# A change to a kernel

A Trainium2 kernel in Tile. Each change is traced through the code before it is run; then its result is given, and at the end why.

## The inputs

From the reference program:

~~~python
kernel_name = 'mk_adj_preln_d4_adj_64_70db6f'
~~~

The reference program's inputs, by name, type and shape:

~~~text
x: float32 [4096, 64]
adj: float32 [4096, 4096]
L0_gnn_intent_embeds: float32 [4096, 32]
L0_gnn_W_sp: float32 [6, 64, 32]
L0_gnn_a_sp: float32 [6, 64]
L0_gnn_W_int: float32 [2, 64, 32]
L0_gnn_a_int: float32 [2, 64]
L0_gnn_W_out: float32 [256, 64]
L0_gnn_a_out: float32 [128]
L1_gnn_r: float32 [1]
L1_gnn_w_att: float32 [128, 1]
L1_gnn_b_att: float32 [1]
L2_gnn_W: float32 [128, 64]
L2_gnn_b: float32 [64]
L3_gnn_weight: float32 [64, 64]
L3_gnn_bias: float32 [64]
~~~

## The kernel

This version passes the check below. Parts that the changes do not touch are left out, as marked.

~~~python
import math
from contextlib import ExitStack, contextmanager
import concourse.bass as bass
import concourse.tile as tile
from concourse import bass_isa, mybir
from concourse.masks import make_identity
from concourse._compat import with_exitstack
F32 = mybir.dt.float32
BF16 = mybir.dt.bfloat16
F16 = mybir.dt.float16
F8 = mybir.dt.float8e4
I32 = mybir.dt.int32
# ... lines 13 to 17 left out
AX = mybir.AxisListType
# ... lines 19 to 21 left out
P = 128
N = 4096
NB = N // P
D = 64
G = 512
# ... lines 27 to 30 left out
ALPHA = 0.2
# ... lines 32 to 47 left out
NS = HW // G
HB = NB // 2
EDGE = 56.0
EDGES4 = 0x38383838
SHIFT_Z = 40.0
# ... lines 53 to 60 stand in the diff
    tc: tile.TileContext,
    x_in: bass.AP,
    adjT: bass.AP,
    intentT: bass.AP,
    W_sp: bass.AP,
# ... lines 66 to 78 left out
):
    nc = tc.nc
    NH, F, O = W_sp.shape[0] + W_int.shape[0], W_sp.shape[1], W_sp.shape[2]
    HS = W_sp.shape[0]
# ... lines 83 to 89 left out
    npool = ctx.enter_context(tc.tile_pool(name="nodes", bufs=1))
    spool = ctx.enter_context(tc.tile_pool(name="small", bufs=2))
# ... lines 92 to 103 left out
    x = npool.tile([P, NB, D], F32, name="x")
    nc.sync.dma_start(x, x_in.rearrange("(b p) f -> p b f", p=P))
    h = npool.tile([P, NB, D], F32, name="h")
# ... lines 107 to 117 left out
    def small(name, width=NB):
        return spool.tile([P, width], F32, name=name, tag=name)
    def layernorm_relu():
        with tc.tile_pool(name="ln", bufs=1) as wide:
            layernorm_relu_in(wide)
    def layernorm_relu_in(wide):
        mean = small("ln_mean")
        nc.vector.tensor_reduce(mean, x, AX.X, ALU.add)
        nc.vector.tensor_scalar(mean, mean, 1.0 / D, None, ALU.mult)
        nc.vector.tensor_tensor(h, x, over(mean, D), ALU.subtract)
# ... lines 128 to 130 left out
        nc.vector.tensor_reduce(var, sq, AX.X, ALU.add)
        nc.scalar.activation(var, var, AF.Sqrt, bias=eps_t, scale=1.0 / D)
# ... lines 133 to 135 left out
    def transpose_to(dst, src, cols, pool, engine_copy):
        ps = pool.tile([P, G], F32, name="tr", tag="misc")
        for b, s in enumerate(src):
            nc.tensor.transpose(ps[:cols, b * P : (b + 1) * P], s, ident)
        engine_copy(dst, ps[:cols, : len(src) * P])
    def row_of(cols, pool):
        ps = pool.tile([P, G], F32, name="row", tag="misc")
        for b in range(GB):
            dg = spool.tile([P, P], F32, name="diag", tag="diag")
# ... lines 145 to 149 left out
    def by_node(acc, width, pool, ps_pool):
        st = pool.tile([width, G], F32, name="sums", tag="sums", bufs=2)
        nc.scalar.copy(st, acc)
# ... lines 153 to 158 left out
    def col_max(values, width, name):
        m = small(name + "_p", width)
        nc.vector.tensor_reduce(m, values.rearrange("p b h -> p h b"), AX.X, ALU.max)
# ... lines 162 to 164 left out
    def attend(work, out_of, at, q, heads, wrow, z, Y):
        m = work.tile([P, JT, G], F32, name="mask", tag="mask")
        nc.vector.tensor_scalar(m, at, 0.0, None, ALU.is_gt)
        for t in range(JT):
            j = q * JT + t
            for hd in range(heads):
                rl = work.tile([P, G], F32, name="rl", tag="rl", bufs=4)
                nc.scalar.activation(
                    rl, wrow[:, hd, :], AF.Relu, bias=neg1_t, scale=z[:, j, hd : hd + 1]
# ... lines 174 to 206 left out
        nc.scalar.activation(dst, t, AF.Exp, scale=1.0 - ALPHA)
    with ExitStack() as l0:
# ... lines 209 to 229 left out
        with ExitStack() as ha:
            hp = ha.enter_context(tc.tile_pool(name="heads", bufs=1))
            work = ha.enter_context(tc.tile_pool(name="hwork", bufs=2))
            ps_acc = ha.enter_context(tc.tile_pool(name="ps_acc", bufs=6, space=PSUM))
# ... lines 234 to 326 left out
                    ps_acc.tile([P, G], F32, name=f"acc{k}", tag="acc") for k in range(NH // 2)
# ... lines 328 to 382 left out
        with ExitStack() as oa:
            hp = oa.enter_context(tc.tile_pool(name="outatt", bufs=1))
            work = oa.enter_context(tc.tile_pool(name="owork", bufs=2))
            ps_acc = oa.enter_context(tc.tile_pool(name="ps_oacc", bufs=2, space=PSUM))
# ... lines 387 to 404 left out
            for g in range(NG):
                wrow = work.tile([P, 1, G], F32, name="wrowo", tag="wrowo")
                row_weights(wrow[:, 0, :], row_of(o1[:, g * GB : (g + 1) * GB], ps), cmax)
                acc = ps_acc.tile([D1, G], F32, name="oacc", tag="acc")
# ... lines 409 to 416 left out
    with ExitStack() as l1:
        lp = l1.enter_context(tc.tile_pool(name="l1", bufs=1))
        wide = l1.enter_context(tc.tile_pool(name="l1wide", bufs=2))
        work = l1.enter_context(tc.tile_pool(name="l1work", bufs=3))
        ps_acc = l1.enter_context(tc.tile_pool(name="ps_vacc", bufs=2, space=PSUM))
# ... lines 422 to 472 left out
        nc.scalar.activation(la, zn, AF.Ln, bias=one_t, scale=1.0)
# ... lines 474 to 488 left out
        for dst, scale, fill in (
            (XA, 1.0, lambda t: (nc.vector.memset(t[:, :, D], 1.0),
                                 nc.vector.tensor_copy(t[:, :, D + 1], a))),
            (LDn, m2c, lambda t: (nc.vector.memset(t[:, :, D], 1.0),
                                  nc.vector.tensor_scalar(t[:, :, D + 1], a, c2, None, ALU.mult))),
            (LDs, -2.0, lambda t: (nc.vector.tensor_copy(t[:, :, D], a),
# ... lines 495 to 511 left out
        with tc.issue_after(both.ins):
            for g in range(NG):
# ... lines 514 to 516 left out
                acc = ps_acc.tile([D1, G], F32, name="vacc", tag="vacc")
# ... lines 518 to 595 left out
        t = wide.tile([P, NB, D], F32, name="hn", tag="wide")
# ... lines 597 to 605 left out
    with ExitStack() as l2:
        lp = l2.enter_context(tc.tile_pool(name="l2", bufs=1))
        work = l2.enter_context(tc.tile_pool(name="l2work", bufs=2))
        ps_acc = l2.enter_context(tc.tile_pool(name="ps_nacc", bufs=2, space=PSUM))
# ... lines 610 to 617 left out
        for g in range(NG):
            acc = ps_acc.tile([D1, G], F32, name="nacc", tag="nacc")
            for q in range(NQ):
                at = load_adj(g, q)
                for t in range(JT):
                    j = q * JT + t
                    nc.tensor.matmul(
                        acc, lhsT=H1[:, j, :], rhs=at[:, t, :], start=(j == 0), stop=(j == NB - 1)
# ... lines 626 to 637 left out
            pz = ps.tile([P, GB, D], F32, name="pz", tag="misc")
# ... lines 639 to 658 left out
    with ExitStack() as l3:
        lp = l3.enter_context(tc.tile_pool(name="l3", bufs=1))
        work = l3.enter_context(tc.tile_pool(name="l3work", bufs=3))
        ps_acc = l3.enter_context(tc.tile_pool(name="ps_sacc", bufs=2, space=PSUM))
# ... lines 663 to 678 left out
        after = lp.tile([P, P], BF16, name="after")
# ... lines 680 to 685 left out
        for g in range(NG):
            hT = work.tile([D, G], F32, name="hT3", tag="hT3")
            transpose_to(
                hT, [h[:, b, :] for b in range(g * GB, (g + 1) * GB)], D, ps, nc.scalar.copy
            )
            pz = ps.tile([P, GB, D], F32, name="psup", tag="misc")
            for b in range(GB):
                nc.tensor.matmul(
                    pz[:, b, :], lhsT=hT[:, b * P : (b + 1) * P], rhs=w3, start=True, stop=True
                )
            nc.vector.tensor_copy(sup[:, g * GB : (g + 1) * GB, :], pz)
        for g in range(NG):
            acc = ps_acc.tile([D, G], F32, name="sacc", tag="sacc")
            later = None
            for q in reversed(range(NQ)):
# ... lines 701 to 703 left out
                for t in reversed(range(JT)):
                    j = q * JT + t
                    pv = ps_cnt.tile([P, G], F32, name="pv", tag="pv")
                    nc.tensor.matmul(
                        pv, lhsT=after, rhs=m[:, t, :], start=True, stop=(later is None)
                    )
                    if later is not None:
                        nc.tensor.matmul(pv, lhsT=ones16, rhs=later, start=False, stop=True)
                    if j > 0:
                        now = work.tile([P, G], BF16, name="later", tag="later")
                        if later is None:
                            nc.gpsimd.tensor_copy(now, m[:, t, :])
                        else:
                            nc.gpsimd.tensor_tensor(now, later, m[:, t, :], ALU.add)
                        later = now
                    e = work.tile([P, G], F32, name="e3", tag="e3")
                    nc.scalar.activation(e, pv, AF.Identity, bias=bias_e, scale=-ONE_EXP)
                    w = work.tile([P, G], I32, name="w3b", tag="w3b")
                    nc.vector.scalar_tensor_tensor(
                        w, e, (127.5 - MAX_NEIGH) * ONE_EXP, e, ALU.is_gt, ALU.mult
                    )
                    nc.tensor.matmul(
                        acc,
# ... lines 727 to 732 left out
            nc.vector.tensor_tensor(
                og,
                by_node(acc, D, work, ps),
# ... lines 736 to 763 left out
):
    nc = tc.nc
    NH, F, O = W_sp.shape[0] + W_int.shape[0], W_sp.shape[1], W_sp.shape[2]
    HS = W_sp.shape[0]
# ... lines 768 to 777 left out
    npool = ctx.enter_context(tc.tile_pool(name="nodes", bufs=1))
    spool = ctx.enter_context(tc.tile_pool(name="small", bufs=2))
    dram = ctx.enter_context(tc.tile_pool(name="scratch", bufs=1, space=DRAM))
# ... lines 781 to 786 left out
    def const(value, name):
        t = consts[:, len(const_names) : len(const_names) + 1]
        const_names.append(name)
# ... lines 790 to 796 left out
    up_t = const(SHIFT_Z, "up_t")
    dn_t = const(-SHIFT_Z, "dn_t")
    x = npool.tile([P, NB, D], F32, name="x")
    halves = [slice(b, b + NB // 2) for b in range(0, NB, NB // 2)]
    def load_x(form="(b p) f -> p b f"):
        for bs in halves:
# ... lines 803 to 809 stand in the diff
            t,
            adjT[q * JT * P : (q + 1) * JT * P, g * G : (g + 1) * G].rearrange(
                "(t p) i -> p t i", p=P
            ),
# ... lines 814 to 817 left out
    def count_odd(pool, c):
        raw = pool.tile([P, HW], F32, name="raw", tag="raw", bufs=2)
        nc.sync.dma_start(raw, adjT[c % NB * P : (c % NB + 1) * P, c // NB * HW : (c // NB + 1) * HW])
        nc.vector.scalar_tensor_tensor(
            raw, raw, 0.0, raw, ALU.is_gt, ALU.not_equal, accum_out=bad[:, c : c + 1]
        )
    todo = iter(range(2 * NB))
    def small(name, width=NB):
        return spool.tile([P, width], F32, name=name, tag=name)
    def layernorm_relu(pool=None, tag="wide"):
        with ExitStack() as ln:
            wide = pool or ln.enter_context(tc.tile_pool(name="ln", bufs=1))
            for bs in halves:
                nb = bs.stop - bs.start
                hb = h[:, bs]
                mean = small("ln_mean", nb)
                nc.vector.tensor_reduce(mean, x[:, bs], AX.X, ALU.add)
                nc.vector.tensor_scalar(mean, mean, 1.0 / D, None, ALU.mult)
                nc.vector.tensor_tensor(hb, x[:, bs], over(mean, D), ALU.subtract)
# ... lines 837 to 839 left out
                nc.vector.tensor_reduce(var, sq, AX.X, ALU.add)
                nc.scalar.activation(var, var, AF.Sqrt, bias=eps_t, scale=1.0 / D)
# ... lines 842 to 844 left out
    def transpose_to(dst, src, cols, pool, engine_copy):
        ps = pool.tile([P, G], F32, name="tr", tag="misc")
        for b, s in enumerate(src):
            nc.tensor.transpose(ps[:cols, b * P : (b + 1) * P], s, ident)
        engine_copy(dst, ps[:cols, : len(src) * P])
    def row_of(cols, pool):
        ps = pool.tile([P, G], F32, name="row", tag="misc")
        for b in range(GB):
            dg = spool.tile([P, P], F32, name="diag", tag="diag")
# ... lines 854 to 858 left out
    def by_node(acc, width, pool, ps_pool):
        st = pool.tile([width, G], F32, name="sums", tag="sums", bufs=2)
        nc.scalar.copy(st, acc)
# ... lines 862 to 867 left out
    def col_max(values, width, name):
        m = small(name + "_p", width)
        nc.vector.tensor_reduce(m, values.rearrange("p b h -> p h b"), AX.X, ALU.max)
# ... lines 871 to 873 left out
    with ExitStack() as l0:
# ... lines 875 to 884 left out
        def out_weights():
            for s in range(2):
                pw = spool.tile([P, NC2, D], F32, name="pw", tag="pw")
# ... lines 888 to 893 left out
                nc.vector.tensor_reduce(rho[:, :, D + s], pw, AX.X, ALU.add)
        def feature_loads(hp):
# ... lines 896 to 900 left out
            nc.sync.dma_start(
                rh[0:F, 0 : HS * O].rearrange("f (h o) -> f h o", o=O),
                W_sp.rearrange("h f o -> f h o"),
            )
            nc.sync.dma_start(
                rh[0:F, HS * O : HO].rearrange("f (h o) -> f h o", o=O),
                W_int.rearrange("h f o -> f h o"),
            )
            ab = hp.tile([F, HS, 2 * O], F32, name="ab")
            for i in range(HI):
                for s in range(2):
                    c0 = HO + s * NH + HS + i
# ... lines 913 to 915 left out
            nc.sync.dma_start(
                ab.rearrange("f h o -> f (h o)"),
                a_sp.rearrange("h o -> (h o)").unsqueeze(0).to_broadcast([F, HS * 2 * O]),
            )
            transfers_after(rh[0:1, HS * O - 8 : HS * O + 8])
# ... lines 921 to 949 left out
        noedge_d = [
            [dram.tile([P, JT, HW], U8, name=f"noedge{q}_{hf}") for hf in range(2)]
# ... lines 952 to 955 left out
        def edges_of(q, hf):
            return adjT[q * JT * P : (q + 1) * JT * P, hf * HW : (hf + 1) * HW].rearrange(
# ... lines 958 to 969 left out
        def split16(hi, lo, src, tmp):
            nc.scalar.copy(hi, src)
            nc.vector.tensor_tensor(tmp, src, hi, ALU.subtract)
            nc.scalar.activation(lo, tmp, AF.Copy, scale=LO)
        def splitb(parts, src, tmp):
            nc.scalar.copy(parts[0], src)
            nc.vector.tensor_tensor(tmp, src, parts[0], ALU.subtract)
            nc.scalar.copy(parts[1], tmp)
            nc.vector.tensor_tensor(parts[2], tmp, parts[1], ALU.subtract)
        def col_maxs(m, n, name):
            full = lp.tile([P, n], F32, name=name)
            nc.gpsimd.partition_all_reduce(full, m, P, RMAX)
            return full
        done_at = []
        @contextmanager
        def behind(*marks):
            with ExitStack() as e:
                for i in marks:
                    e.enter_context(tc.issue_after(i))
                yield
        @contextmanager
        def in_order():
            traced = nc.cur_bb.bb.instructions
            mark = traced[-1]
            yield
            start = next(k for k in reversed(range(len(traced))) if traced[k] is mark) + 1
# ... lines 996 to 1008 left out
        def staggered(*streams):
            live, left = [], list(streams)
            while live or left:
                if left:
                    live.append(left.pop(0))
                live = [g for g in live if next(g, g) is not g]
        def split_edges(pool, srow, negs, edges, n, step=DVE_STEP, others=True, bufs=2):
# ... lines 1016 to 1018 left out
            for i in range(2):
                if (n + i) % step == step - 1:
                    nc.vector.tensor_scalar(
                        st[:, i, :].bitcast(U8), srow, negs[:, i : i + 1], EDGE, ALU.is_gt, ALU.mult
                    )
                else:
                    at.append(
                        nc.scalar.activation(
                            st[:, i, :], srow, AF.Sign, bias=negs[:, i : i + 1], scale=-1.0
                        )
                    )
            B = pool.tile([P, 2, w], U8, name="B", tag="B", bufs=bufs)
            at.append(
                nc.vector.tensor_tensor(
                    B.bitcast(I32), st.bitcast(I32), edges.bitcast(I32), ALU.bitwise_and
# ... lines 1034 to 1036 left out
            if not others:
                return B.bitcast(F8), None
            C = pool.tile([P, 2, w], U8, name="C", tag="C", bufs=2)
            nc.vector.tensor_tensor(C.bitcast(I32), B.bitcast(I32), edges.bitcast(I32), ALU.bitwise_xor)
            return B.bitcast(F8), C.bitcast(F8)
        MB = 4 * O
# ... lines 1043 to 1046 left out
        nt = lp.tile([P, NB, NH], F32, name="nt")
        wn = lp.tile([P, NB, NH], F32, name="wn")
        YD = lp.tile([P, NB, 4, NH], BF16, name="YD")
        Mh = lp.tile([P, NH], F32, name="Mh")
        meanq = lp.tile([P, NH, 2, O], F16, name="meanq")
        nc.gpsimd.memset(YD, 0.0)
        srow_d = dram.tile([NH, N], F32, name="srow_d")
        YB_d = dram.tile([NH, P, NB * MB], BF16, name="YB_d")
        YC_d = dram.tile([NH, P, NB * 2 * O], F16, name="YC_d")
        fz = lp.tile([P, 2, NB, NH], F32, name="fz")
        fd = lp.tile([P, NB, NH, 6], BF16, name="fd")
        Z_d = dram.tile([NB // 4, P, (NH - 1) * 4 * O], F32, name="Z_d")
        vpool = ea.enter_context(tc.tile_pool(name="values", bufs=2))
        epool = ea.enter_context(tc.tile_pool(name="signs", bufs=2))
        by_g = h.rearrange("p b d -> p (b d)").rearrange("p (s i) -> p s i", i=G)
        x_flat = x.rearrange("p b d -> p (b d)")
        def value_tiles():
            return (
                vpool.tile([P, NB, MB], BF16, name="ybh", tag="ybh"),
                vpool.tile([P, NB, 2 * O], F16, name="ych", tag="ych"),
            )
        def denominators(hd, yb):
            nc.gpsimd.memset(yb[:, :, 3 * O + 6 :], 0.0)
            nc.vector.tensor_copy(yb[:, :, 3 * O : 3 * O + 6], fd[:, :, hd, :])
# ... lines 1071 to 1089 stand in the diff
            yield from value_part(hd, yb, yc, slice(0, NB), src, 0, pz)
            yield from value_part(hd, yb, yc, slice(0, NB), src, 1, src)
        def factor_parts(i, fs):
            nc.vector.tensor_scalar(fs, fz[:, i], VAL, None, ALU.mult)
            yield 1
            parts = [fd[:, :, :, 3 * i + c] for c in range(3)]
            for c in range(2):
                nc.scalar.copy(parts[c], fs)
                yield 1
                nc.vector.tensor_tensor(fs if c == 0 else parts[2], fs, parts[c], ALU.subtract)
                yield 1
        with ExitStack() as pa:
            hp = pa.enter_context(tc.tile_pool(name="prep", bufs=1))
# ... lines 1103 to 1111 left out
            nc.vector.tensor_reduce(Mh, pm.rearrange("p (h o) -> p h o", o=O), AX.X, ALU.max)
            nc.scalar.activation(Mh, Mh, AF.Sqrt, scale=1.03 * D)
# ... lines 1114 to 1139 left out
            rows = spool.tile([P, 1], F32, name="rows")
            nc.vector.tensor_reduce(
                rows, ident.rearrange("p (q c) -> p q c", q=NS)[:, :, 0], AX.X, ALU.add
            )
            fsum = spool.tile([F, 1], F32, name="fsum")
            frep = spool.tile([F, P], F32, name="frep")
            srow0 = vpool.tile([P, HW], F32, name="srow", tag="srow")
            now = value_tiles()
            with in_order():
                nc.vector.tensor_reduce(fsum, FT[0:F, :], AX.X, ALU.add)
                for b0 in range(0, NB, 8):
# ... lines 1151 to 1160 left out
                    nc.scalar.copy(z0[:, b0 : b0 + 8], pw[:, :, 2 * NH :])
                tt = st16[:, :, NH:]
                tm = spool.tile([P, NH], F32, name="tm")
                nc.vector.tensor_reduce(tm, tt.rearrange("p b h -> p h b"), AX.X, ALU.max)
                cm = col_maxs(tm, NH, "cmax")
                transfers_after(cm[0:1, 0:1], *(first_half(q) for q in range(NQ // 2, NQ)))
                cm = cm.unsqueeze(1).to_broadcast([P, NB, NH])
                nc.vector.tensor_scalar(nt, tt, -1.0, None, ALU.mult)
                nc.vector.tensor_scalar(frep, fsum.to_broadcast([F, P]), 1.0 / N, None, ALU.mult)
# ... lines 1170 to 1176 stand in the diff
                    nc.tensor.matmul(
                        pr, lhsT=srep, rhs=FT[:, g * G : (g + 1) * G], start=True, stop=True
                    )
                    (nc.vector.tensor_copy if g % 2 else nc.scalar.copy)(
                        srow0[:, g * G : (g + 1) * G], pr
                    )
                pzs = [work.tile([P, NB // 2, O], F32, name="pz", tag="pz") for _ in halves]
                fss = [work.tile([P, NB, NH], F32, name="fs", tag="fs") for _ in range(2)]
                staggered(
                    value_part(0, *now, halves[0], z0[:, halves[0]], 0, pzs[0]),
                    factor_parts(0, fss[0]),
                    factor_parts(1, fss[1]),
                    value_part(0, *now, halves[0], z0[:, halves[0]], 1, z0[:, halves[0]]),
                )
                denominators(0, now[0])
                staggered(
                    value_part(0, *now, halves[1], z0[:, halves[1]], 0, pzs[1]),
                    value_part(0, *now, halves[1], z0[:, halves[1]], 1, z0[:, halves[1]]),
                )
# ... lines 1196 to 1202 stand in the diff
                    for q in range(4):
                        g = k * 4 + q
                        nc.tensor.matmul(
                            pr[q * O : (q + 1) * O, :],
                            lhsT=rs,
# ... lines 1208 to 1210 left out
                        )
                    nc.scalar.copy(sr[:, k, :], pr)
                pss = ps.tile([P, HO], F32, name="pss", tag="misc")
                nc.tensor.matmul(pss, lhsT=frep, rhs=rhq, start=True, stop=True)
                mean = work.tile([P, NH, O], F32, name="mean", bufs=1)
# ... lines 1216 to 1222 stand in the diff
                    sr[q * O : q * O + NH],
                )
        with ExitStack() as ha:
            hp = ha.enter_context(tc.tile_pool(name="heads", bufs=2))
            work = ha.enter_context(tc.tile_pool(name="hwork", bufs=1))
            ps_acc2 = ha.enter_context(tc.tile_pool(name="ps_acc2", bufs=1, space=PSUM))
            ps = ha.enter_context(tc.tile_pool(name="ps_misc", bufs=2, space=PSUM))
            ps_acc = ha.enter_context(tc.tile_pool(name="ps_acc", bufs=1, space=PSUM))
            def other_products(k):
# ... lines 1232 to 1234 left out
                for b in range(0, 4, 2):
# ... lines 1236 to 1245 left out
                    (nc.vector.tensor_copy if b else nc.scalar.copy)(
# ... lines 1247 to 1254 left out
            for hf in range(2):
                if hf == 1:
                    mres = []
                    for q in range(NQ):
                        m = mpool.tile([P, JT, HW], U8, name="mres", tag="mres")
                        nc.sync.dma_start(m, mask_d[q][1])
                        mres.append(m)
                fme = work.tile([P, NH, HB], F32, name="fme", tag="fme")
                emh = work.tile([P, HB], F32, name="emh", tag="emh")
                em4 = work.tile([P, G], F16, name="em4", tag="em4")
                for hd in range(NH):
                    first = hd == 0
                    srow = srow0
                    if hf or hd:
                        srow = vpool.tile([P, HW], F32, name="srow", tag="srow")
                        nc.sync.dma_start(
                            srow,
                            srow_d[hd : hd + 1, hf * HW : (hf + 1) * HW].to_broadcast([P, HW]),
                        )
                    yb, yc = now
                    ybd, ycd = (
                        d.rearrange("h p (b c) -> h p b c", b=NB) for d in (YB_d, YC_d)
                    )
                    coming = iter(())
                    if hf == 0:
                        nc.sync.dma_start(ybd[hd], yb)
                        nc.sync.dma_start(ycd[hd], yc)
                    if hf == 0 and hd + 1 < NH:
                        zt = free[hd % 2]
                        if not first:
                            load_products(zt, hd + 1)
                        now = value_tiles()
                        coming = value_steps(hd + 1, *now, zt, free[2])
                    elif hf == 0 or hd + 1 < NH:
# ... lines 1289 to 1309 stand in the diff
                                acc[k * O : (k + 1) * O, :],
                                lhsT=values,
                                rhs=moving(k),
                                start=start,
                                stop=stop,
                            )
                        return ins.ins
                    if first:
                        dm = ps.tile([P, G], F32, name="dm", tag="misc")
# ... lines 1319 to 1325 stand in the diff
                            srow,
# ... lines 1327 to 1365 stand in the diff
                                    )
                            if first:
                                with behind(sums):
                                    add_up(
# ... lines 1370 to 1377 left out
                        if hf == 0 and hd > 0 and j0 % (NB // 2) == 8 and later:
                            transfers_after(B.bitcast(U8)[0:1, 0, 0:4], *later.pop(0))
                        if hf == 0 and first and j0 // 2 < NB // 4:
                            with behind(sums, *done_at):
                                other_products(j0 // 2)
                        if hf == 0 and first and j0 == NB // 2:
                            load_products(zt, hd + 1)
                        if j0 >= (NB // 2 + 4 if first else NB // 2 - 4):
# ... lines 1386 to 1388 left out
                        if j0 == 2 and pending:
                            pending()
                            pending = None
                    if first:
                        dsum = by_g[:, 3]
                        nc.scalar.copy(dsum, dm)
# ... lines 1395 to 1406 left out
                                fme[:, :, k * GB : (k + 1) * GB].rearrange("p h b -> p b h"),
                                pf[:, :, k, :],
                            )
                        nc.vector.tensor_scalar(emh, fme[:, 0, :], 0.0, VAL, ALU.is_equal, ALU.mult)
# ... lines 1411 to 1432 stand in the diff
                        nm = work.tile([P, HB, O], F32, name="nm", tag="nm")
                        rd = work.tile([P, HB], F32, name="rd", tag="rd", bufs=2)
                        def by_block(s):
                            pt = ps.tile([P, GB, NS, O], F32, name="pt", tag="misc")
                            for b in range(GB):
                                nc.tensor.transpose(
                                    pt[:, b].rearrange("p k o -> p (k o)"),
                                    ev[:, s, b * P : (b + 1) * P],
# ... lines 1441 to 1449 left out
                        nc.vector.tensor_reduce(grouped(rd), pt[:, :, :, 0:3], AX.X, ALU.add)
                        nc.vector.tensor_reduce(grouped(rd2), pt[:, :, :, 3:6], AX.X, ALU.add)
                        nc.vector.tensor_tensor(rd, rd, wh, ALU.mult)
                        nc.vector.tensor_tensor(rd, rd, rd2, ALU.subtract)
# ... lines 1454 to 1467 left out
                        nc.scalar.activation(ng, nm, AF.Relu, scale=-1.0)
                        nc.scalar.activation(ng, ng, AF.Exp, scale=-1.0)
# ... lines 1470 to 1475 left out
                        for bq in range(NS):
                            hT = by_g[:, 3]
                            transpose_to(
                                hT, [num[:, bq * GB + b, :] for b in range(GB)], P, ps, nc.scalar.copy
# ... lines 1480 to 1489 left out
                            ws = who[:, hf * HB + bq * GB : hf * HB + (bq + 1) * GB, :]
# ... lines 1491 to 1499 left out
        NK = HO2 // G
        OB = HO2 // P
        with ExitStack() as ob:
            hp = ob.enter_context(tc.tile_pool(name="outatt", bufs=1))
            work = ob.enter_context(tc.tile_pool(name="owork", bufs=2))
            ps_acc = ob.enter_context(tc.tile_pool(name="ps_oacc", bufs=7, space=PSUM))
            ps = ob.enter_context(tc.tile_pool(name="ps_omisc", bufs=1, space=PSUM))
            tm = spool.tile([P, 1], F32, name="otm")
            nc.vector.tensor_reduce(tm, who[:, :, D + 1], AX.X, ALU.max)
            omax = col_maxs(tm, 1, "omax")
# ... lines 1510 to 1512 left out
            nc.scalar.copy(ro, pr)
# ... lines 1514 to 1521 left out
            nc.scalar.activation(wno, wno, AF.Exp, scale=1.0 - ALPHA, bias=dn_t)
            td = hp.tile([P, NB], F32, name="td")
            nc.vector.tensor_scalar(td, who[:, :, D + 1], omax, None, ALU.subtract)
            fz = hp.tile([P, 2, NB], F32, name="fzo")
            nc.scalar.activation(fz[:, 0], td, AF.Exp, bias=up_t)
            nc.scalar.activation(fz[:, 1], td, AF.Exp, scale=ALPHA)
            MO = 3 * D + 6
            YB = hp.tile([P, NB, MO], BF16, name="YBo")
            YC = hp.tile([P, NB, 2, D], F16, name="YCo")
            YDo = hp.tile([P, NB, O], BF16, name="YDo")
            nc.vector.memset(YDo, 0.0)
            for i in range(2):
                fs = work.tile([P, NB], F32, name="fso", tag="fso")
                nc.vector.tensor_scalar(fs, fz[:, i], VAL, None, ALU.mult)
                splitb([YB[:, :, 3 * D + 3 * i + c] for c in range(3)], fs, fs)
            nc.vector.tensor_copy(YDo[:, :, 0:3], YB[:, :, 3 * D + 3 :])
            mm = spool.tile([P, 2], F32, name="mm")
            nc.vector.tensor_reduce(mm[:, 0:1], who[:, :, 0:D], AX.XY, ALU.max)
            nc.vector.tensor_reduce(mm[:, 1:2], who[:, :, 0:D], AX.XY, ALU.min)
            nc.vector.tensor_scalar(mm[:, 1:2], mm[:, 1:2], -1.0, None, ALU.mult)
            m1 = spool.tile([P, 1], F32, name="m1")
            nc.vector.tensor_reduce(m1, mm, AX.X, ALU.max)
            Mo = col_maxs(m1, 1, "Mo")
# ... lines 1545 to 1554 left out
            mean = hp.tile([P, D], F32, name="omean")
# ... lines 1556 to 1562 left out
            OG = 8
            for b0 in range(0, NB, OG):
                bs = slice(b0, b0 + OG)
                for i in range(2):
                    fq = work.tile([P, OG], F32, name="fq", tag="fq")
                    nc.vector.tensor_scalar(fq, fz[:, i, bs], Qo, None, ALU.mult)
                    pz = work.tile([P, OG, D], F32, name="pzo", tag="pzo")
# ... lines 1570 to 1594 left out
            for u in range(4):
                us = slice(u * HO2, (u + 1) * HO2)
                hs = slice((u % 2) * HO2, (u % 2 + 1) * HO2)
                acc1, acc2, accC = (
# ... lines 1599 to 1602 left out
                for q in range(NQ):
# ... lines 1604 to 1612 left out
                    for t in range(JT):
                        j = q * JT + t
                        fl = dict(start=(j == 0), stop=(j == NB - 1))
# ... lines 1616 to 1619 left out
                        B, C = Bs[:, t % 2], Cs[:, t % 2]
# ... lines 1621 to 1670 left out
                for i, acc in enumerate(acc1 + acc2 + accC):
                    ev = work.tile([P, G], F32, name="evo", tag="evo", bufs=6)
# ... lines 1673 to 1675 left out
                for k in range(NK):
                    nm = work.tile([P, GB, D], F32, name="nmo", tag="nmo")
                    pn = ps.tile([P, GB, D + 2], F32, name="pno", tag="misc")
                    for b in range(GB):
                        bs = slice(b * P, (b + 1) * P)
# ... lines 1681 to 1751 left out
    with tc.tile_pool(name="l1wide", bufs=2) as wide:
# ... lines 1753 to 1763 left out
        nc.scalar.activation(la, zn, AF.Ln, bias=one_t, scale=1.0)
        nc.scalar.activation(lb, zn, AF.Ln, bias=one_t, scale=-1.0)
# ... lines 1766 to 1803 left out
    def pairs_fast(es, VQ):
# ... lines 1805 to 1817 left out
        with ExitStack() as ss:
            wide = ss.enter_context(tc.tile_pool(name="pfwide", bufs=2))
            ps = ss.enter_context(tc.tile_pool(name="ps_pf", bufs=4, space=PSUM))
            parts = wide.tile([P, 3, NB], F32, name="parts")
# ... lines 1822 to 1865 left out
        with ExitStack() as ss:
# ... lines 1867 to 1936 left out
            def sums(batch):
# ... lines 1938 to 1986 left out
        with tc.tile_pool(name="ps_vt", bufs=2, space=PSUM) as ps:
            for g in range(NG):
# ... lines 1989 to 1992 left out
                bs = slice(g * GB, (g + 1) * GB)
# ... lines 1994 to 2027 left out
        t = wide.tile([P, NB, D], F32, name="hn", tag="wide")
# ... lines 2029 to 2038 left out
    def layers_fast(es):
        HO2 = N // 4
        NK = HO2 // G
# ... lines 2042 to 2053 left out
        with ExitStack() as l2:
            lp = l2.enter_context(tc.tile_pool(name="l2f", bufs=1))
            work = l2.enter_context(tc.tile_pool(name="l2fwork", bufs=2))
            ps_acc = l2.enter_context(tc.tile_pool(name="ps_nacc", bufs=5, space=PSUM))
# ... lines 2058 to 2066 left out
            OG = 8
            for b0 in range(0, NB, OG):
                bs = slice(b0, b0 + OG)
# ... lines 2070 to 2074 left out
            for hf in range(2):
# ... lines 2076 to 2106 left out
                ev = work.tile([P, NS, G], F32, name="ev2", tag="ev2", bufs=1)
# ... lines 2108 to 2119 left out
                for g in range(NS):
                    b0 = hf * HB + g * GB
                    bs = slice(b0, b0 + GB)
# ... lines 2123 to 2142 left out
                    pz = ps.tile([P, GB, D], F32, name="pz", tag="misc")
# ... lines 2144 to 2163 left out
        with ExitStack() as l3:
            lp = l3.enter_context(tc.tile_pool(name="l3f", bufs=1))
            work = l3.enter_context(tc.tile_pool(name="l3fwork", bufs=2))
            ps_acc = l3.enter_context(tc.tile_pool(name="ps_sacc", bufs=2, space=PSUM))
# ... lines 2168 to 2214 left out
            for g in range(NG):
# ... lines 2216 to 2219 left out
                pz = ps.tile([P, GB, D], F32, name="psup", tag="misc")
# ... lines 2221 to 2224 left out
                bs = slice(g * GB, (g + 1) * GB)
                nc.scalar.copy(SS[:, bs, 0, :], pz)
                lo = work.tile([P, GB, D], F32, name="lo3", tag="lo3")
                nc.vector.tensor_tensor(lo, pz, SS[:, bs, 0, :], ALU.subtract)
                nc.scalar.activation(SS[:, bs, 1, :], lo, AF.Copy, scale=LO)
            for u in range(4):
                hs = slice((u % 2) * HO2, (u % 2 + 1) * HO2)
                accs = [ps_acc.tile([P, G], F32, name="sacc", tag="sacc") for _ in range(NK)]
                def add_up(j, w):
                    for k in range(NK):
                        nc.tensor.matmul(
                            accs[k],
                            lhsT=SS[:, j].rearrange("p s d -> p (s d)"),
                            rhs=w[:, k * G : (k + 1) * G].bitcast(BF16),
                            start=(j == 0),
                            stop=(j == NB - 1),
                        )
# ... lines 2242 to 2273 left out
                ev = work.tile([P, NK, G], F32, name="ev3", tag="ev3")
# ... lines 2275 to 2295 left out
    def after_pairs(pairs):
        with ExitStack() as es:
# ... lines 2298 to 2301 left out
            wide = es.enter_context(tc.tile_pool(name="finwide", bufs=2))
            fl = es.enter_context(tc.tile_pool(name="fin", bufs=1))
# ... lines 2304 to 2342 left out
def kernel(**inputs):
# ... lines 2344 to 2350 left out
    for name in _INS:
# ... lines 2352 to 2354 left out
        args.append(nc.dram_tensor(f"in_{name}_dram", a.shape, _mybir.dt.from_np(a.dtype), kind="ExternalInput").ap())
    for i, (shape, dtype) in enumerate(_OUTS):
        dt = _mybir.dt.from_np(_np.dtype(dtype))
        args.append(nc.dram_tensor(f"out_{i}_dram", shape, dt, kind="ExternalOutput").ap())
# ... lines 2359 to 2363 left out
~~~

## The check

Each version is built for the chip and then run in the instruction-level simulator with its race detector on. The run must end, and the outputs must be finite and agree with the reference within bounds. A version can fail by a data race, a semaphore race, a deadlock, NaN or inf, wrong values, a read of memory that it has not written, or a refusal by the build. The simulator fills memory that was never written with NaN and refuses most reads of bytes that still belong to an earlier tile. Tile gives a tile its slot at its first write; tiles of one tag take their slots in the order in which the code first writes them, while other ready work may be reordered; a deadlock over slots is found when the kernel is built.

## Change 1, to the kernel above

~~~diff
--- before.py
+++ after.py
@@ -53,8 +53,8 @@
 VAL = float(1 << 14)
 LO = float(1 << 11)
 DVE_STEP = 6
-HEAD_STEPS = 4, 4
-ALL_STEPS = 2, 5
+SPREAD = 18.0
+HEAD_STEPS = 3, 4
 @with_exitstack
 def general_kernel(
     ctx: ExitStack,
@@ -803,7 +803,7 @@
             nc.sync.dma_start(x[:, bs], x_in.rearrange(form, p=P)[:, bs])
     load_x("(p b) f -> p b f")
     h = npool.tile([P, NB, D], F32, name="h")
-    bad = npool.tile([P, 2 * NB], F32, name="bad")
+    bad = npool.tile([P, 2 * NB + 1], F32, name="bad")
     def load_adj(apool, g, q):
         t = apool.tile([P, JT, G], F32, name="adj", tag="adj")
         nc.sync.dma_start(
@@ -1071,19 +1071,22 @@
         def value_part(hd, yb, yc, bs, src, s, pz):
             nc.vector.tensor_tensor(pz, src, over(fz[:, s, bs, hd], O), ALU.mult)
             yield 1
-            if s == 0:
+            if s == 0 and hd >= HS:
                 parts = [yb[:, bs, c * O : (c + 1) * O] for c in range(3)]
                 for c in range(2):
                     nc.scalar.copy(parts[c], pz)
                     yield 1
                     nc.vector.tensor_tensor(pz if c == 0 else parts[2], pz, parts[c], ALU.subtract)
                     yield 1
-            else:
-                nc.scalar.copy(yc[:, bs, 0:O], pz)
-                yield 1
-                nc.vector.tensor_tensor(pz, pz, yc[:, bs, 0:O], ALU.subtract)
-                yield 1
-                nc.scalar.activation(yc[:, bs, O:], pz, AF.Copy, scale=LO)
+                return
+            y = yc if s else yb.bitcast(F16)
+            hi, lo = (y[:, bs, c * O : (c + 1) * O] for c in range(2))
+            nc.scalar.copy(hi, pz)
+            yield 1
+            nc.vector.tensor_tensor(lo if s else pz, pz, hi, ALU.subtract)
+            yield 1
+            if s == 0:
+                nc.scalar.activation(lo, pz, AF.Copy, scale=LO)
                 yield 1
         def value_steps(hd, yb, yc, src, pz):
             denominators(hd, yb)
@@ -1170,7 +1173,8 @@
                 nc.vector.tensor_tensor(tt, tt, cm, ALU.subtract)
                 nc.vector.tensor_tensor(wn, st16[:, :, 0:NH], cm, ALU.add)
                 nc.vector.tensor_scalar(wn, wn, EXP_CAP, None, ALU.min)
-                nc.scalar.activation(fz[:, 0], tt, AF.Exp, bias=up_t)
+                nc.scalar.activation(fz[:, 0, :, 0:HS], tt[:, :, 0:HS], AF.Exp)
+                nc.scalar.activation(fz[:, 0, :, HS:], tt[:, :, HS:], AF.Exp, bias=up_t)
                 nc.scalar.activation(fz[:, 1], tt, AF.Exp, scale=ALPHA)
                 for g in range(HW // G):
                     pr = (ps, ps2)[g % 2].tile([P, G], F32, name="psr", tag="misc")
@@ -1196,7 +1200,10 @@
                 nc.vector.tensor_copy(
                     YD[:, :, 0:3, :].rearrange("p b c h -> p b h c"), fd[:, :, :, 3:]
                 )
-                nc.scalar.activation(wn, wn, AF.Exp, scale=1.0 - ALPHA, bias=dn_t)
+                nc.scalar.activation(wn[:, :, 0:HS], wn[:, :, 0:HS], AF.Exp, scale=1.0 - ALPHA)
+                nc.scalar.activation(
+                    wn[:, :, HS:], wn[:, :, HS:], AF.Exp, scale=1.0 - ALPHA, bias=dn_t
+                )
                 sr = x_flat[:, 0 : 2 * G].rearrange("p (k i) -> p k i", k=2)
                 for k in range(2):
                     pr = ps.tile([P, G], F32, name="prs", tag="misc")
@@ -1216,7 +1223,14 @@
                 nc.vector.tensor_scalar(
                     mean, pss.rearrange("p (h o) -> p h o", o=O), rows, None, ALU.mult
                 )
-                split16(meanq[:, :, 0, :], meanq[:, :, 1, :], mean, mean)
+                nc.scalar.copy(meanq[:, :, 0, :], mean)
+                nc.vector.tensor_tensor(meanq[:, :, 1, :], mean, meanq[:, :, 0, :], ALU.subtract)
+                tn = spool.tile([P, NH], F32, name="tn")
+                nc.vector.tensor_reduce(tn, nt.rearrange("p b h -> p h b"), AX.X, ALU.max)
+                tn = col_maxs(tn, NH, "tmin")
+                nc.vector.tensor_tensor(tn, tn, cm[:, 0, :], ALU.add)
+                nc.vector.tensor_scalar(tn, tn, SPREAD, None, ALU.is_gt)
+                nc.vector.tensor_reduce(bad[:, 2 * NB :], tn[:, 0:HS], AX.X, ALU.max)
             for q in range(4):
                 nc.sync.dma_start(
                     srow_d.rearrange("h (k q i) -> h q k i", k=2, q=4)[:, q],
@@ -1289,21 +1303,19 @@
                         now = value_tiles()
                         nc.sync.dma_start(now[0], ybd[(hd + 1) % NH])
                         nc.sync.dma_start(now[1], ycd[(hd + 1) % NH])
-                    all_step = ALL_STEPS[hf]
-                    NM = len(range(1, NB // 2, all_step))
-                    ycn = hp.tile([P, 8, 2, 2 * O], F16, name="ycn", tag="ycn")[:, 0:NM]
-                    nc.vector.tensor_scalar(
-                        ycn,
-                        yc.rearrange("p (n i) c -> p n i c", i=2)[:, 1::all_step],
-                        -1.0,
-                        None,
-                        ALU.mult,
-                    )
+                    spatial = hd < HS
+                    ycn = hp.tile([P, NB, 2 * O], F16, name="ycn", tag="ycn")
+                    nc.vector.tensor_scalar(ycn, yc, -1.0, None, ALU.mult)
                     accB, accC = (
                         (ps_acc, ps_acc2)[hd % 2].tile([P, G], F32, name=n, tag=n)
                         for n in ("accB", "accC")
                     )
                     accL, accD = (ps_acc.tile([P, G], F32, name=n, tag=n) for n in ("accL", "accD"))
+                    parts = [(accB, yb[:, :, c * O : (c + 1) * O]) for c in range(3)]
+                    if spatial:
+                        y = yb.bitcast(F16)
+                        parts = [(a, y[:, :, c * O : (c + 1) * O]) for c, a in enumerate((accB, accL))]
+                    parts.append((accD, yb[:, :, 3 * O :]))
                     def add_up(acc, values, moving, start, stop):
                         for k in range(NS):
                             ins = nc.tensor.matmul(
@@ -1319,7 +1331,10 @@
                     for j0 in range(0, NB, 2):
                         q = j0 // JT
                         t0 = j0 % JT
-                        whole = j0 // 2 % all_step == 1
+                        if spatial:
+                            whole = j0 // 2 % 3 > 0
+                        else:
+                            whole = j0 // 2 % (5 if hf else 2) == 1
                         edges = mres[q][:, t0 : t0 + 2, :]
                         B, C = split_edges(
                             epool,
@@ -1327,39 +1342,35 @@
                             nt[:, j0 : j0 + 2, hd],
                             edges,
                             j0 + hd * NB,
-                            HEAD_STEPS[hf],
+                            HEAD_STEPS[not spatial],
                             not whole,
                             3,
                         )
                         if whole:
                             C = edges.bitcast(F8)
                         for i, j in enumerate(range(j0, j0 + 2)):
-                            fl = dict(start=(j == 0), stop=(j == NB - 1))
-                            def of(t, i=i):
-                                return lambda k: t[:, i, k * G : (k + 1) * G]
-                            for c in range(3):
-                                add_up(
-                                    accB,
-                                    yb[:, j, c * O : (c + 1) * O],
-                                    of(B),
-                                    start=(j == 0 and c == 0),
-                                    stop=(j == NB - 1 and c == 2),
+                            for n, (acc, y) in enumerate(parts):
+                                sums = add_up(
+                                    acc,
+                                    y[:, j],
+                                    lambda k, i=i: B[:, i, k * G : (k + 1) * G],
+                                    start=j == 0 and (n == 0 or acc is not parts[n - 1][0]),
+                                    stop=j == NB - 1 and (acc is not accB or n == len(parts) - 2 - spatial),
                                 )
-                            sums = add_up(accD, yb[:, j, 3 * O :], of(B), **fl)
                         for i, j in enumerate(range(j0, j0 + 2)):
-                            for c, acc in enumerate((accC, accL)):
+                            for c in range(2):
                                 cs = slice(c * O, (c + 1) * O)
                                 add_up(
-                                    acc,
+                                    accC,
                                     yc[:, j, cs],
                                     lambda k, i=i: C[:, i, k * G : (k + 1) * G],
-                                    start=(j == 0),
+                                    start=j == 0 and c == 0,
                                     stop=False,
                                 )
                                 if whole:
                                     add_up(
-                                        acc,
-                                        ycn[:, j0 // 2 // all_step, i, cs],
+                                        accC,
+                                        ycn[:, j, cs],
                                         lambda k, i=i: B[:, i, k * G : (k + 1) * G],
                                         start=False,
                                         stop=False,
@@ -1411,22 +1422,23 @@
                         nc.vector.tensor_tensor(
                             fme, fme, emh.unsqueeze(1).to_broadcast([P, NH, HB]), ALU.add
                         )
-                    for c, acc in enumerate((accC, accL)):
+                    for c in range(2):
                         for k in range(NS):
                             nc.tensor.matmul(
-                                acc[k * O : (k + 1) * O, :],
+                                accC[k * O : (k + 1) * O, :],
                                 lhsT=meanq[k * O : (k + 1) * O, hd, c, :],
                                 rhs=em4[k * O : (k + 1) * O, :],
                                 start=False,
-                                stop=True,
+                                stop=c == 1,
                             )
                     ev = by_g
                     nc.vector.tensor_copy(ev[:, 0, :], accD)
+                    nc.scalar.copy(ev[:, 1, :], accB)
                     nc.scalar.copy(ev[:, 2, :], accC)
-                    nc.scalar.copy(ev[:, 1, :], accB)
-                    nc.vector.scalar_tensor_tensor(
-                        ev[:, 2, :], accL, 1.0 / LO, ev[:, 2, :], ALU.mult, ALU.add
-                    )
+                    if spatial:
+                        nc.vector.scalar_tensor_tensor(
+                            ev[:, 1, :], accL, 1.0 / LO, ev[:, 1, :], ALU.mult, ALU.add
+                        )
                     def finish_unit(hf=hf, hd=hd, ev=ev, fme=fme):
                         wh = wn[:, hf * HB : (hf + 1) * HB, hd]
                         num = x.rearrange("p b d -> p (b d)").rearrange("p (b c) -> p b c", b=HB)
~~~

### Trace

1. The hunks in order.
- a. `ALL_STEPS` goes, `SPREAD = 18.0` comes, `HEAD_STEPS` becomes `3, 4`.
- b. `bad` grows from 64 to 65 columns.
- c. `value_part`: the three bf16 parts remain for `hd >= HS`; spatial heads write an fp16 hi/lo pair into `yb.bitcast(F16)`; the lo of `yc` loses its `LO` scale.
- d, e. The exps into `fz[:, 0]` and `wn` split at `HS`; spatial heads lose the ±40 bias.
- f. `meanq` lo is unscaled; new `tn` and `tmin`; a write of `bad[:, 64:]`.
- g. `ycn` grows to `[P, NB, 2*O]` in pool `heads`; the `parts` list is new.
- h. New `whole` rule; the matmuls into `accB`, `accL`, `accD`, `accC` get new flags.
- i. Mean matmuls go to `accC` only; `accL` is folded into `ev[:, 1]` for spatial heads.

2. Sizes. `acc[k * O : (k + 1) * O, :]` over `NS` blocks, `sr[q * O : q * O + NH]` for q in 0..3, and `pt` of `[P, GB, NS, O]` point to O = 32, NS = 4, HW = 2048. `MB = 4 * O` = 128, so `yb` is `[128, 32, 128]` bf16, with 256 bytes per block and 8192 per partition. Head 0 is spatial whenever HS ≥ 1: `W_sp` fills `rh[0:F, 0 : HS * O]`, and `transfers_after(rh[0:1, HS * O - 8 : HS * O + 8])` needs HS*O ≥ 8.

3. Who writes `yb` for head 0? The tile comes from `now = value_tiles()` in pool `values`, tag `ybh`, and is fresh.
- `value_part(0, *now, halves[0], ..., 0, pzs[0])`: s = 0, hd = 0 < HS, so the three-part branch is skipped. `hi` is columns 0..31 and `lo` columns 32..63 of the fp16 view, which has the same 2-byte width. Blocks 0..15.
- The same call for `halves[1]` covers blocks 16..31, same columns.
- `denominators(0, now[0])`: `memset(yb[:, :, 3 * O + 6 :], 0.0)` covers columns 102..127, and the `tensor_copy` covers 96..101.
- The s = 1 calls write `yc` only.
Before the change `parts[2]` wrote columns 64..95. Now the printed lines hold no writer for columns 64..95, bytes 128..191 of each block.

4. Do the matmuls read that gap? For a spatial head `parts` is `(accB, y[:, :, 0:32])`, `(accL, y[:, :, 32:64])`, `(accD, yb[:, :, 96:])`. None touches 64..95, so TensorE stays clear of it.

5. Does anything else read it? In the head loop at hf = 0, hd = 0: `yb, yc = now`, then `if hf == 0: nc.sync.dma_start(ybd[hd], yb)`. The source is the whole tile, all 32 blocks by 128 columns. This line is unchanged and unconditional for hf = 0. It reads columns 64..95 of every block, which the tile `ybh` has not written. The slot holds either bytes never written or bytes of an earlier tile. Lines 921 to 949, 1103 to 1169 and 1248 to 1254 are partly left out; the tile is created after most of them, and the passing version had no cause to write these columns twice. On the printed lines the gap is read.

6. Later heads. Tag `ybh` has `bufs=2`. Head 1 takes the second slot through `value_steps(1, ...)`; head 2 takes the slot of head 0. For a spatial head 2, columns 64..95 are again unwritten under the new tile, and `dma_start(ybd[2], yb)` reads them. At hf = 1 `dma_start(now[0], ybd[(hd + 1) % NH])` carries the gap back, where step 4 shows no matmul consumes it. The gap therefore never reaches an output as NaN; the fault is the read itself.

7. Hunk c on `yc`. With s = 1, `hi` is `yc[:, bs, 0:O]`, and `tensor_tensor(lo, pz, hi, subtract)` writes `yc[:, bs, O:2*O]`. Both halves are written, so `dma_start(ycd[hd], yc)` and `tensor_scalar(ycn, yc, -1.0, ...)` read only written bytes. The generator yields 3 times for s = 1, 4 for spatial s = 0, 5 otherwise; fewer steps than before cannot starve the consumer at lines 1386 to 1388, which are left out.

8. Flags into `accB`, `accL`, `accD`. Spatial: len(parts) = 3. At j = 0, n = 0 starts `accB`, n = 1 starts `accL` (not `accB`), n = 2 starts `accD`. At j = 31, `accB` stops on n == 3 − 2 − 1 = 0, and the others stop since they are not `accB`. Non-spatial: len = 4; n = 0 starts, n = 1 and 2 see the same `accB` and do not start, n = 3 starts `accD`; stop on n == 2. At j = 16 no flag is set. The Trainium skill, "PSUM — Partial Sum Buffer", states that a first matmul clears the written-bits of its bank only on the quadrants it writes; each k writes partitions 32k..32k+31, so the four groups stay independent.

9. Flags into `accC`. At j0 = 0, `whole` is 0 % 3 > 0 = False (spatial) and 0 % 2 == 1 = False; j = 0, c = 0 starts, c = 1 adds the unscaled lo. At j0 = 2 a spatial head is whole: `C = edges`, and `ycn[:, 2, cs]` with `B` subtracts. At j0 = 30, 15 % 3 = 0, not whole. The mean matmuls stop at c = 1. Hi and lo share one scale, matching `meanq` lo in hunk f. `mean` is read after `meanq[:, :, 0, :]` is written, fp32 minus fp16 into fp16 on VectorE.

10. `accL` for a non-spatial head is declared, never written and never read, since the fold is under `if spatial`. Tile gives a slot at first write, so it takes none. How the builder treats an untouched tile is not printed, and the Trainium skill does not say.

11. Space. `ycn` goes from 8·2·64·2 = 2048 to 32·64·2 = 4096 bytes, times `bufs=2`: 4096 bytes more per partition while `heads` is open. `tn`, `tmin` and one column of `bad` are small. Some of the other pools are left out, so no total can be formed; a refusal for space is possible, not shown.

12. Values. For spatial heads `fz[:, 0]` = exp(tt − cm) ≤ 1 and `wn` loses exp(−40), so the product keeps its scale. `fd` is VAL·fz in bf16; the scaling of `src` is left out. The lo, times `LO` = 2048, is undone by `1.0 / LO` on `accL` into `ev[:, 1]`, after `nc.scalar.copy(ev[:, 1, :], accB)` in program order. `tn` = max(−t) + max(t) is the spread, with `nt` formed before `tt` is shifted. `bad[:, 64]` is written once; its reader is left out.

13. Weighing. Flags, scales and `yc` close. A refusal for 4 KiB of space or for the untouched `accL` would come first but rests on unseen lines. The read of step 5 happens on every schedule, at head 0 of hf = 0: `nc.sync.dma_start(ybd[hd], yb)` takes columns 64..95 that no printed line writes. The doubt is whether NaN fill passes through a DMA unflagged at head 0; a reused slot still points to refusal. The forecast is a read of unwritten or foreign bytes.

Verdict before the run: it reads memory that it has not written, or goes out of bounds (chance of passing: 12 in 100).

### Result

The version read memory that it had not written, or went out of bounds.

~~~text
RuntimeError: Attempt to read data for sbuf tensor ybh_304 (id: 57) accessed memory that's partially uninitialized
~~~

## Trying a fix

Steps 3 and 5 found this fault. The message's `ybh_304` is a tile of tag `ybh`; id 57 is its own number. "Partially uninitialized" fits columns 64..95, unwritten for a spatial head but taken by `nc.sync.dma_start(ybd[hd], yb)`. Filling them in `denominators` covers every spatial head, as well as the reload from `YB_d`.

~~~diff
--- before.py
+++ after.py
@@ -1068,4 +1068,6 @@
         def denominators(hd, yb):
             nc.gpsimd.memset(yb[:, :, 3 * O + 6 :], 0.0)
+            if hd < HS:
+                nc.gpsimd.memset(yb[:, :, 2 * O : 3 * O], 0.0)
             nc.vector.tensor_copy(yb[:, :, 3 * O : 3 * O + 6], fd[:, :, hd, :])
         def value_part(hd, yb, yc, bs, src, s, pz):
~~~

For a spatial head the fp16 pair fills columns 0..63, the new memset 64..95, the copy 96..101 and the old memset 102..127, so the store reads only written bytes. The ranges are disjoint and no tile grows. One more GpSimd instruction per spatial head brings little risk. The build has already accepted the space and the untouched `accL`; what remains is a value fault in the new scales or the left-out reader of `bad`. Chance of passing: 80 in 100.

The patched version passed the check.

The run confirms that filling `2 * O : 3 * O` is enough for the check, with outputs within bounds; the patched version was not run on a chip. It removes the refused read and adds no order beyond the tile's own dependencies. No printed matmul of a spatial head takes those columns, so on the printed lines the memset changes no output and serves only to satisfy the check. It gives up one memset per spatial head, and the filler still travels to `YB_d` and back. Narrowing both DMAs would be the other place. The scale changes passed together, none tested alone.

## Why change 1 failed

The deciding rule comes from the check: most reads of a tile, this DMA's included, may cover only bytes written under that tile, whether or not anything later uses them. Before the change, `parts[2]` filled the third range for every head, so the whole-tile store was covered.

By the code, a chip would copy the gap to `YB_d` and back, and no printed matmul would consume it, so the outputs would not depend on it.

The trace in hindsight. Step 5 decided it, on the gap found in step 3; both hold. The column, byte and quadrant numbers of the trace, and those of the try, rest on O = 32, inferred from slices; the gap `2*O:3*O` holds for any O. Steps 5, 7 and 12 leaned on left-out lines. The results settle the doubts: the read was refused, not passed on as NaN (step 13), the build accepted the larger `ycn` (step 11) and the untouched `accL` (step 10), and the values held with the new scales (step 12). The message does not name the head or the instruction. The later spatial heads of step 6 are covered as well, since `denominators` runs for each head's tile.

To carry over. When a change makes one branch write fewer parts of a tile, list every reader that spans the dropped part, including unchanged DMAs that spill the whole tile to DRAM, and check that each column they read still has a writer on that branch.
